# Selective state-space scan, diagonal state-space layer and two mixture-of-experts blocks

A Trainium2 kernel in raw Bass, and a series of changes to it. Each change is traced through the code, then its result is given.

The kernel takes eight sequences of 512 steps through a selective state-space scan, layer norms, two mixture-of-experts blocks and a diagonal state-space layer. Each engine runs a loop of turns in which `weave` issues 128 scan pairs and slips the `pre_a` tasks of the next sequence and the `post` tasks of the previous one between them, each at a fixed slot. ScalarE computes decays into the two-deep PSUM ring `da`, VectorE scans duos of pairs, TensorE multiplies, transposes and sums, and Pool does norm arithmetic and elementwise products. Banks H, G and Y are shared by many matrix products, and `before` turns each product's place in `PE_STEPS` into the `filled` and `drained` counts that hand the bank over. All other order between engines comes from further counting semaphores, so a wait is safe only if its producer does not sit behind it in a circle of queues.

## The inputs

The reference program's inputs, by name, type and shape:

~~~text
L0_attn_a_x: float32 [8, 512, 128]
L0_attn_a_Wi: float32 [128, 512]
L0_attn_a_bi: float32 [512]
L0_attn_a_Wx: float32 [256, 384]
L0_attn_a_bx: float32 [384]
L0_attn_a_Wdt: float32 [64, 256]
L0_attn_a_bdt: float32 [256]
L0_attn_a_A_log: float32 [256, 64]
L0_attn_a_Dp: float32 [256]
L0_attn_a_Wo: float32 [256, 128]
L0_attn_a_bo: float32 [128]
L0_attn_a_gamma: float32 [128]
L0_attn_a_beta: float32 [128]
L0_attn_b_Lambda_re: float32 [64]
L0_attn_b_Lambda_im: float32 [64]
L0_attn_b_B: float32 [64, 128, 2]
L0_attn_b_C: float32 [128, 64, 2]
L0_attn_b_D: float32 [128]
L0_attn_b_log_step: float32 [64, 1]
L0_ffn_Wg: float32 [128, 8]
L0_ffn_W1: float32 [8, 128, 256]
L0_ffn_W2: float32 [8, 128, 256]
L0_ffn_W3: float32 [8, 256, 128]
~~~

## The kernel

This version passes the check below. Parts that the changes do not touch are left out, as marked.

~~~python
from contextlib import ExitStack
import concourse.bass as bass
from concourse import mybir
ALU = mybir.AluOpType
ACT = mybir.ActivationFunctionType
F32 = mybir.dt.float32
BF16 = mybir.dt.bfloat16
I32 = mybir.dt.int32
AX_X = mybir.AxisListType.X
NB, L, D = 8, 512, 128
DI, NS = 256, 64
E, HID = 8, 256
TT = L // 128
PAIRS = DI // 2
HALF = PAIRS // 2
QUADS, PER_QUAD = 4, 16
EPS = 1e-5
LOWEST = -1e30
DUOS, DUO_HALF = PAIRS // 2, PAIRS // 4
D_RING, W_RING, H_RING = 2, 3, 4
CHUNKS, PER_CHUNK = 4, 4
SUM_AT = 6
Y_LAG = 4
ADD_LAG = 1
PI = 3.141592653589793
MOE_AT = {1: 26, 2: 92}
QUARTER_SLOTS = {1: 7, 2: 7}
def tile_at(m, j):
    return QUARTER_SLOTS[m] * j // 4
def output_at(m, e):
    return tile_at(m, 2 * e + 1) + 1 + Y_LAG
S5_AT = MOE_AT[1] + output_at(1, E - 1) + ADD_LAG + 1
GATES_AT, RES_AT = 24, 36
MATRICES_AT = 46
PRE_AT = 61
LN_AT = [PRE_AT - 8, 7, 17, S5_AT, MOE_AT[2] - 10]
RSTD_LAG, NORM_LAG = 4, 6
ROUTE = 14
EARLY_LOADS, LATE_LOADS = 20, 15
GAP_TILE = 2
PE_STEPS = [
    (5, "post", "Y", "z"), (MOE_AT[1] - 1, "post", "Y", "x1T"), (MOE_AT[1], "post", "Y", "lg1"),
    (S5_AT + 8, "post", "Y", "uT"), (S5_AT + 10, "post", "H", "P1"), (S5_AT + 10, "post", "Y", "P2"),
    (S5_AT + 17, "post", "H", "s5"), (S5_AT + 20, "post", "Y", "s5t"),
    (MOE_AT[2] - 2, "post", "Y", "x3T"), (MOE_AT[2], "post", "Y", "lg2"),
] + [(PRE_AT + _n, "pre", _b, _name) for _n, _b, _name in (
    (0, "H", "xnT"), (2, "G", "in0"), (3, "H", "in1"), (5, "G", "in2"), (6, "H", "in3"), (10, "G", "draw"),
    (11, "H", "Bp"), (12, "G", "C0"), (13, "H", "C1"), (16, "G", "dt0"), (17, "H", "dt1"))]
for _m, _s in MOE_AT.items():
    PE_STEPS += [(_s + tile_at(_m, _j), "post", "H", f"h{_m}_{_j}") for _j in range(2 * E)]
    PE_STEPS += [(_s + tile_at(_m, _j) + 1, "post", "G", f"g{_m}_{_j}") for _j in range(2 * E)]
    PE_STEPS += [(_s + output_at(_m, _e), "post", "Y", f"y{_m}_{_e}") for _e in range(E)]
PE_STEPS.sort(key=lambda s: (s[0], s[1] != "post"))
SLOT = {name: slot for slot, _, _, name in PE_STEPS}
BANK = {name: bank for _, _, bank, name in PE_STEPS}
def tile_of(k):
    return k // HALF, (k % HALF) // QUADS, k % QUADS
def before_in_ring(duo, ring):
    return duo - ring if duo >= ring else max(d for d in range(DUOS) if d % ring == duo % ring) - DUOS
def moe_pe(m):
    return sorted([(MOE_AT[m], "lg", 0)] + [(MOE_AT[m] + tile_at(m, j), "h", j) for j in range(2 * E)]
                  + [(MOE_AT[m] + tile_at(m, j) + 1, "g", j) for j in range(2 * E)]
                  + [(MOE_AT[m] + output_at(m, e), "y", e) for e in range(E)], key=lambda s: s[0])
def moe_v(m):
    return sorted([(MOE_AT[m] + tile_at(m, j) + 1, "h", j) for j in range(2 * E)]
                  + [(MOE_AT[m] + tile_at(m, j) + 2, "g", j) for j in range(2 * E)]
                  + [(MOE_AT[m] + output_at(m, e) + 1 + ADD_LAG, "y", e) for e in range(E)], key=lambda s: s[0])
class Turn:
    def __init__(self, b, pre, post, pres, posts):
        self.b, self.pre, self.post, self.pres, self.posts = b, pre, post, pres, posts
    def before(self, name):
        bank = BANK[name]
        steps = [s for s in PE_STEPS if s[2] == bank]
        per = {kind: sum(s[1] == kind for s in steps) for kind in ("pre", "post")}
        here = [s[3] for s in steps if (s[1] == "pre" and self.pre) or (s[1] == "post" and self.post)]
        return 1 + self.pres * per["pre"] + self.posts * per["post"] + here.index(name)
def both(one, other):
    left = [[next(g), g] for g in (one, other)]
    while left:
        first = min(left, key=lambda n: n[0])
        yield first[0]
        first[0] = next(first[1], None)
        left = [n for n in left if n[0] is not None]
def known(n, below):
    return isinstance(n, int) and n < below
def weave(pair, tasks):
    todo = [[t, next(t, None)] for t in tasks]
    for slot in range(PAIRS if pair else 0):
        pair(slot)
        for t in todo:
            while t[1] is not None and t[1] <= slot:
                t[1] = next(t[0], None)
    while any(t[1] is not None for t in todo):
        t = min((t for t in todo if t[1] is not None), key=lambda t: t[1])
        t[1] = next(t[0], None)
def hybrid_kernel(nc, x, Wi, bi, Wx, bx, Wdt, bdt, A_log, Dp, Wo, bo, gamma, beta, Lre, Lim, SB, SC, SD, log_step,
                  Wg, W1, W2, W3, c_ident, c_sel, c_wsum, c_rev, u_rows, out):
    d_rows = nc.dram_tensor("d_rows", (NB, DI, L), F32, kind="Internal").ap()
    b_rows = nc.dram_tensor("b_rows", (NB, NS, L), F32, kind="Internal").ap()
    with ExitStack() as ctx:
        def sb(name, shape, dt=F32):
            return ctx.enter_context(nc.sbuf_tensor(name, shape, dt))
        def sem(name):
            return ctx.enter_context(nc.semaphore(name))
        wi = sb("wi", [128, 2 * DI]); wx = sb("wx", [128, 2, 2 * NS + DI])
        wdt = sb("wdt", [NS, DI]); wo = sb("wo", [128, 2, D]); wg = sb("wg", [128, E])
        w1 = sb("w1", [128, E, HID]); w2 = sb("w2", [128, E, HID]); w3 = sb("w3", [128, E, 2, D])
        ident = sb("ident", [128, 128])
        wsum = sb("wsum", [128, 32])
        rev = sb("rev", [128, E])
        hbi = sb("hbi", [128, 4]); bxd = sb("bxd", [NS, 1]); bxb = sb("bxb", [NS, 1]); bxc = sb("bxc", [128, 2])
        bdts = sb("bdts", [128, 2]); dps_ = sb("dps_", [128, 2]); bcs = sb("bcs", [128, 3, D])
        one_col = sb("one_col", [128, 1]); mhalf = sb("mhalf", [128, TT])
        al = sb("al", [128, 2 * QUADS, PER_QUAD]); nega = al
        s5p = sb("s5p", [128, 3]); s5w = sb("s5w", [128, 32]); s5i = sb("s5i", [128, 1], I32)
        mb = sb("mb", [128, 2, 128]); mc = sb("mc", [128, 2, 128])
        cosT = sb("cosT", [128, L]); sinT = sb("sinT", [128, L]); rT = sb("rT", [128, L]); sdt = sb("sdt", [128, 1])
        xnew = sb("xnew", [128, TT, D]); xn = sb("xn", [128, TT, D]); xnT = sb("xnT", [128, L])
        th = sb("th", [128, 2, L]); vh = sb("vh", [128, 2, L]); spa, du, dl = th, th, vh
        xs = sb("xs", [128, 2, L]); sres = sb("sres", [128, 2, L])
        draw = sb("draw", [NS, L]); btmp = sb("btmp", [NS, L]); cm = sb("cm", [128, 2, L])
        dr = sb("dr", [128, 2, QUADS, L]); ur = sb("ur", [128, 2, QUADS, L]); br = sb("br", [128, PER_QUAD, L])
        cg = sb("cg", [128, 2, L]); xd = sb("xd", [128, 2, L]); resa = sb("resa", [128, TT, D])
        w = sb("w", [128, W_RING, 2, L]); h = sb("h", [128, H_RING, 2, L])
        y3 = sb("y3", [128, 2, L])
        z = sb("z", [128, TT, D]); x1 = sb("x1", [128, TT, D]); nrm = sb("nrm", [128, TT, D]); nT = sb("nT", [128, L])
        bst = sb("bst", [128, 5, TT, 6]); bag = sb("bag", [128, 5, TT, 2]); var = sb("var", [128, 5, TT]); rs = sb("rs", [128, 5, TT]); nm = sb("nm", [128, 5, TT])
        lg = sb("lg", [128, TT, E]); rt = sb("rt", [128, 6, TT, E]); rc = sb("rc", [128, 4, TT])
        tq = sb("tq", [128, 2, L]); sq = sb("sq", [128, 2, L]); aq = sb("aq", [128, 4, L])
        rows, ones1 = aq[0:1, 0, 0:3 * D].rearrange("a (n c) -> a n c", n=3), aq[0:1, 1, 0:128]
        sbt, sct = z[0:NS, 0:2, :].rearrange("p a c -> p (a c)").rearrange("p (h j) -> p h j", j=2), z[:, 2, :].rearrange("p (n j) -> p n j", j=2)
        bb, cc = nrm[0:NS, :, :], x1[:, 0:2, :].rearrange("p j (c n) -> p j c n", c=2)
        zt = [tq[:, 0, :], tq[:, 1, :], sq[:, 0, :], sq[:, 1, :]]
        yT = zt[2]
        banks = {n: ctx.enter_context(nc.psum_tensor("bank" + n, [128, 512], F32)) for n in "HGY"}
        da = [ctx.enter_context(nc.psum_tensor(f"da{j}", [128, 2, 512], F32)) for j in range(D_RING)]
        ys = ctx.enter_context(nc.psum_tensor("ys", [128, 512], F32))
# ... lines 138 to 148 left out
        gate_ready = sem("gate_ready"); skip_ready = sem("skip_ready"); direct_ready = sem("direct_ready"); c_ready = sem("c_ready"); res_ready = sem("res_ready")
        stats_ready = [sem(f"stats_ready{k}") for k in range(5)]; moments_ready = [sem(f"moments_ready{k}") for k in range(5)]; variance_ready = [sem(f"variance_ready{k}") for k in range(5)]
        rstd_ready = [sem(f"rstd_ready{k}") for k in range(5)]; normed = [sem(f"normed{k}") for k in range(5)]
        tanh_ready = sem("tanh_ready"); biased_ready = sem("biased_ready"); abs_ready = sem("abs_ready"); relu_ready = sem("relu_ready"); exp_ready = sem("exp_ready"); log_ready = sem("log_ready")
        inputs_ready = sem("inputs_ready")
# ... lines 154 to 159 left out
        def turns(eng, pre_a, scan, post):
            weave(None, [pre_a(Turn(-1, True, False, 0, 0))])
            scan(Turn(0, True, False, 1, 0))
            with eng.Fori(1, NB - 1) as b:
                scan(Turn(b, True, True, b + 1, b - 1))
            scan(Turn(NB - 1, False, True, NB, NB - 2))
            weave(None, [post(Turn(NB, False, True, NB, NB - 1))])
        def tasks_of(t, pre_a, post, extra=()):
            return ([post(t)] if t.post else []) + ([pre_a(t)] if t.pre else []) + list(extra)
        @block.sync
        def _(sp):
            loaded = []
            def load(dst, src):
                loaded.append(sp.dma_start(dst, src).then_inc(loads if len(loaded) < EARLY_LOADS else late_loads, 16))
            def load_columns(dst, src, at, n):
                for m in range(n):
                    load(dst[:, m:m + 1], src[at + 128 * m:at + 128 * (m + 1)].rearrange("(p a) -> p a", a=1))
# ... lines 177 to 204 left out
            def store_b(t):
                i = t.b + 1
                sp.wait_ge(drained[BANK["Bp"]], t.before("Bp") + 1)
                sp.nop(nofuse=True)
                sp.dma_start(b_rows[i], btmp[:, :]).then_inc(b_stored, 16)
            def store_steps(t, half):
                i = t.b + 1
                for n, rows_ in enumerate((d_rows, u_rows)):
                    if n == 0:
                        sp.wait_ge(drained[BANK[f"dt{half}"]], t.before(f"dt{half}") + 1)
                    else:
                        sp.wait_ge(inputs_ready, 2 * i + half + 1)
                    sp.nop(nofuse=True)
                    sp.dma_start(rows_[i, 128 * half:128 * half + 128, :].rearrange("(i q) t -> q i t", q=QUADS), (dl, du)[n][:, half, :]).then_inc(steps_stored[half], 16)
# ... lines 219 to 238 left out
            def pre_a(t):
                i = t.b + 1
                first = known(t.b, 0)
                if not first:
                    yield PRE_AT - 14
                    sp.wait_ge(normed[0], 4 * i)
                    sp.nop(nofuse=True)
                    sp.dma_start(xnew[:, :, :], x[i].rearrange("(a p) c -> p a c", p=128)).then_inc(x_in, 16)
                yield SLOT["Bp"] + 4
                store_b(t)
                yield HALF + 18
                for chunk in range(CHUNKS if first else 1):
                    load_b(i, chunk)
                yield SLOT["dt1"] + 10
                store_steps(t, 0)
                yield SLOT["dt1"] + 12
                load_steps(i, 0)
                yield SLOT["dt1"] + 14
                store_steps(t, 1)
                if first:
                    load_steps(i, 1)
                else:
                    for chunk in (1, 2):
                        yield HALF + 18 + 16 * chunk
                        load_b(i, chunk)
            def post(t):
                c = t.b - 1
                yield 0
                if not known(c, 1):
                    sp.wait_ge(x_out, 16 * c)
                    sp.nop(nofuse=True)
                sp.dma_start(x1[:, :, :], x[c].rearrange("(a p) c -> p a c", p=128)).then_inc(residual_in, 16)
                yield PAIRS - 1
                sp.wait_ge(sequence_done, c + 1)
                sp.nop(nofuse=True)
                sp.dma_start(out[c].rearrange("(a p) c -> p a c", p=128), x1[:, :, :]).then_inc(x_out, 16)
            def scan(t):
                def pair(k):
                    if k == 0 and not known(t.b, 1):
                        load_b(t.b, CHUNKS - 1)
                        load_steps(t.b, 1)
                weave(pair, tasks_of(t, pre_a, post))
# ... lines 281 to 288 left out
        def _(pe):
            def claim(t, name):
                pe.wait_ge(drained[BANK[name]], t.before(name))
                return banks[BANK[name]]
            def is_filled(t, name, ins):
                ins.then_inc(filled[BANK[name]], 1)
            def turn_tiles(t, name, src):
                p = claim(t, name)
                for a in range(TT):
                    ins = nc.tensor.transpose(p[:, a * 128:(a + 1) * 128], src(a), ident[:, :])
                is_filled(t, name, ins)
# ... lines 300 to 315 left out
            def pre_a(t):
                i = t.b + 1
                yield SLOT["xnT"]
                pe.wait_ge(normed[0], 4 * i + 4)
                turn_tiles(t, "xnT", lambda a: xn[:, a, :])
                for m in range(4):
                    yield SLOT[f"in{m}"]
                    p = claim(t, f"in{m}")
                    if m == 0:
                        pe.wait_ge(drained[BANK["xnT"]], t.before("xnT") + 1)
                    is_filled(t, f"in{m}", nc.tensor.matmul(p[:, :], wi[:, m * 128:(m + 1) * 128], xnT[:, :],
                                                            start=True, stop=True))
                for name, lhs in (("draw", lambda k: wx[:, k, 0:NS]), ("Bp", lambda k: wx[:, k, NS:2 * NS]),
                                  ("C0", lambda k: wx[:, k, 2 * NS:2 * NS + 128]),
                                  ("C1", lambda k: wx[:, k, 2 * NS + 128:2 * NS + 256])):
                    yield SLOT[name]
                    p = claim(t, name)
                    if name == "draw":
                        for m in range(2):
                            pe.wait_ge(drained[BANK[f"in{m}"]], t.before(f"in{m}") + 1)
                    o = p[0:NS, :] if name in ("draw", "Bp") else p[:, :]
                    for k in range(2):
                        ins = nc.tensor.matmul(o, lhs(k), xs[:, k, :], start=(k == 0), stop=(k == 1))
                    is_filled(t, name, ins)
                for m in range(2):
                    yield SLOT[f"dt{m}"]
                    p = claim(t, f"dt{m}")
                    if m == 0:
                        pe.wait_ge(drained[BANK["draw"]], t.before("draw") + 1)
                    is_filled(t, f"dt{m}", nc.tensor.matmul(p[:, :], wdt[:, m * 128:(m + 1) * 128], draw[:, :],
                                                            start=True, stop=True))
# ... lines 347 to 374 left out
            def post(t):
                c = t.b - 1
                yield SLOT["z"]
                p = claim(t, "z")
                pe.wait_ge(ys_taken, 2 * c + 2)
                for a in range(TT):
                    for k in range(2):
                        ins = nc.tensor.matmul(p[:, a * 128:(a + 1) * 128], y3[:, k, a * 128:(a + 1) * 128], wo[:, k, :],
                                               start=(k == 0), stop=(k == 1))
                is_filled(t, "z", ins)
                yield from moe(t, 1)
                yield SLOT["uT"]
                pe.wait_ge(normed[3], 4 * c + 4)
                turn_tiles(t, "uT", lambda a: nrm[:, a, :])
                yield SLOT["P1"]
                for k, name in enumerate(("P1", "P2")):
                    p = claim(t, name)
                    if k == 0:
                        pe.wait_ge(drained[BANK["uT"]], t.before("uT") + 1)
                    is_filled(t, name, nc.tensor.matmul(p[:, :], mb[:, k, :], nT[:, :], start=True, stop=True))
                yield SLOT["s5"]
                p = claim(t, "s5")
                pe.wait_ge(real_ready, c + 1)
                nc.tensor.matmul(p[:, :], mc[:, 0, :], zt[0], start=True, stop=False)
                pe.wait_ge(drained[BANK["P2"]], t.before("P2") + 1)
                is_filled(t, "s5", nc.tensor.matmul(p[:, :], mc[:, 1, :], zt[1], start=False, stop=True))
                yield SLOT["s5t"]
                pe.wait_ge(drained[BANK["s5"]], t.before("s5") + 1)
                turn_tiles(t, "s5t", lambda a: yT[:, a * 128:(a + 1) * 128])
                yield from moe(t, 2)
# ... lines 405 to 414 left out
                def pair(k):
                    if k % 4 == SUM_AT % 4 and k >= SUM_AT:
                        sum_states((k - SUM_AT) // 4)
                def tail():
                    yield PAIRS
                    for group in range((PAIRS - 1 - SUM_AT) // 4 + 1, PAIRS // 4):
                        sum_states(group)
# ... lines 422 to 424 left out
        def _(act):
            A = nc.scalar.activation
            def got(t, name):
                act.wait_ge(filled[BANK[name]], t.before(name) + 1)
                return banks[BANK[name]]
            def copy_out(t, name, dst, src=None, func=ACT.Copy, **kw):
                p = got(t, name)
                A(dst, p[:, :] if src is None else src(p), func, **kw).then_inc(drained[BANK[name]], 1)
# ... lines 433 to 444 left out
            def normalize(k, i, at, src, dst):
                yield at + NORM_LAG
                act.wait_ge(rstd_ready[k], 3 * i + 3)
                for a in range(TT):
                    A(dst[:, a, :], src[:, a, :], ACT.Identity, bias=nm[:, k, a:a + 1], scale=rs[:, k, a:a + 1]).then_inc(normed[k], 1)
            def pre_a(t):
                i = t.b + 1
                yield from normalize(0, i, LN_AT[0], xnew, xn)
                yield SLOT["xnT"] + 1
                copy_out(t, "xnT", xnT[:, :])
                for m in range(4):
                    yield SLOT[f"in{m}"] + 1
                    p = got(t, f"in{m}")
                    if m >= 2:
                        act.wait_ge(drained[BANK[f"in{m - 2}"]], t.before(f"in{m - 2}") + 1)
                    elif not known(i, 1):
                        act.wait_ge(steps_stored[m], 32 * i)
                    A(th[:, m % 2, :], p[:, :], ACT.Tanh, bias=hbi[:, m:m + 1], scale=0.5).then_inc(tanh_ready, 1)
                    A(p[:, :], p[:, :], ACT.Identity, bias=hbi[:, m:m + 1], scale=0.5).then_inc(biased_ready, 1)
                yield SLOT["draw"] + 1
                copy_out(t, "draw", draw[:, :], lambda p: p[0:NS, :], ACT.Identity, bias=bxd[:, 0:1])
                yield SLOT["Bp"] + 1
                if not known(i, 1):
                    act.wait_ge(b_stored, 16 * i)
                    act.wait_ge(gate_ready, 2 * i)
                copy_out(t, "Bp", btmp[:, :], lambda p: p[0:NS, :], ACT.Identity, bias=bxb[:, 0:1])
                for m in range(2):
                    yield SLOT[f"C{m}"] + 1
                    copy_out(t, f"C{m}", cm[:, m, :], None, ACT.Identity, bias=bxc[:, m:m + 1])
                for m in range(2):
                    yield SLOT[f"dt{m}"] + 1
                    p = got(t, f"dt{m}")
                    act.wait_ge(drained[BANK[f"in{m + 2}"]], t.before(f"in{m + 2}") + 1)
                    A(spa[:, m, :], p[:, :], ACT.Abs, bias=bdts[:, m:m + 1]).then_inc(abs_ready, 1)
                    A(p[:, :], p[:, :], ACT.Relu, bias=bdts[:, m:m + 1]).then_inc(relu_ready, 1)
                yield SLOT["dt1"] + 2
                act.wait_ge(abs_ready, 2 * i + 2)
                A(spa[:, :, :], spa[:, :, :], ACT.Exp, scale=-1.0).then_inc(exp_ready, 1)
                yield SLOT["dt1"] + 4
                act.wait_ge(exp_ready, i + 1)
                A(spa[:, :, :], spa[:, :, :], ACT.Ln, bias=one_col[:, 0:1]).then_inc(log_ready, 1)
            def moe(t, m):
                c = t.b - 1
                yield SLOT[f"x{2 * m - 1}T"] + 1
                copy_out(t, f"x{2 * m - 1}T", nT[:, :])
                for j in range(2 * E):
                    yield SLOT[f"h{m}_{j}"] + 1
                    p = got(t, f"h{m}_{j}")
                    if j >= 2:
                        act.wait_ge(drained[BANK[f"h{m}_{j - 2}"]], t.before(f"h{m}_{j - 2}") + 1)
                    A(tq[:, j % 2, :], p[:, :], ACT.Tanh, scale=0.5).then_inc(hidden_tanh_ready, 1)
                    if j == GAP_TILE:
                        act.wait_ge(gap_ready, 2 * c + m)
                        A(rc[:, 2, :], rc[:, 3, :], ACT.Tanh, scale=0.5).then_inc(gap_tanh_ready, 1)
            def post(t):
                c = t.b - 1
                yield from normalize(1, c, LN_AT[1], z, nrm)
                yield from normalize(2, c, LN_AT[2], x1, nrm)
                yield from moe(t, 1)
                yield from normalize(3, c, LN_AT[3], x1, nrm)
                yield SLOT["uT"] + 1
                copy_out(t, "uT", nT[:, :])
                yield from normalize(4, c, LN_AT[4], x1, nrm)
                yield from moe(t, 2)
            def skips(t):
                b = t.b
                for half in range(2):
                    yield GATES_AT + 3 * half
                    if half == 0 and not known(b, 1):
                        act.wait_ge(ys_taken, 2 * b)
                    A(xd[:, half, :], xs[:, half, :], ACT.Copy, scale=dps_[:, half:half + 1]).then_inc(skip_ready, 1)
            def scan(t):
                def pair(k):
# ... lines 518 to 523 left out
                    A(da[duo % D_RING][:, k % 2, 1:L], dr[:, half, q, 1:L], ACT.Exp,
                      scale=nega[:, QUADS * half + q, n:n + 1]).then_inc(decay_ready, 1)
                weave(pair, [skips(t)] + tasks_of(t, pre_a, post, [diagonal_setup()] if known(t.b, 1) else []))
            turns(act, pre_a, scan, post)
        @block.gpsimd
        def _(pool):
            G = nc.gpsimd
            def rstd(k, i, at):
                yield at
                pool.wait_ge(variance_ready[k], i + 1)
                G.tensor_tensor(rs[:, k, :], var[:, k, :], mhalf[:, :], ALU.pow).then_inc(rstd_ready[k], 1)
                pool.wait_ge(rstd_ready[k], 3 * i + 1)
                G.tensor_tensor(nm[:, k, :], bag[:, k, :, 0], rs[:, k, :], ALU.mult).then_inc(rstd_ready[k], 1)
                pool.wait_ge(rstd_ready[k], 3 * i + 2)
                G.tensor_scalar(nm[:, k, :], nm[:, k, :], -1.0, None, ALU.mult).then_inc(rstd_ready[k], 1)
            pool.wait_ge(loads, 16 * EARLY_LOADS)
            pool.wait_ge(late_loads, 16 * LATE_LOADS)
            flat3 = w3[:, :, :, :].rearrange('p e k c -> p (e k c)')
            G.tensor_scalar(flat3, flat3, 0.25, None, ALU.mult).then_inc(outputs_scaled, 1)
            pool.wait_ge(setup_done, 1)
            def pre_a(t):
                i = t.b + 1
                yield from rstd(0, i, LN_AT[0] + RSTD_LAG)
                for half in range(2):
                    yield SLOT["dt1"] + 11 + 2 * half
                    if half == 0:
                        for m in range(4):
                            pool.wait_ge(drained[BANK[f"in{m}"]], t.before(f"in{m}") + 1)
                    pool.wait_ge(drained[BANK[f"dt{half}"]], t.before(f"dt{half}") + 1)
                    G.tensor_tensor(du[:, half, :], dl[:, half, :], xs[:, half, :], ALU.mult).then_inc(inputs_ready, 1)
            def post(t):
                c = t.b - 1
                yield from rstd(1, c, LN_AT[1] + RSTD_LAG)
                pool.wait_ge(residual_in, 16 * c + 16)
                G.tensor_tensor(x1[:, :, :], x1[:, :, :], bcs[:, 2:3, :].to_broadcast([128, TT, D]), ALU.add).then_inc(shifted_ready, 1)
                yield LN_AT[1] + NORM_LAG + 3
                pool.wait_ge(normed[1], 4 * c + 4)
                G.tensor_tensor(nrm[:, :, :], nrm[:, :, :], bcs[:, 1:2, :].to_broadcast([128, TT, D]), ALU.mult).then_inc(scaled_ready, 1)
                pool.wait_ge(scaled_ready, c + 1)
                pool.wait_ge(shifted_ready, c + 1)
                G.tensor_tensor(x1[:, :, :], nrm[:, :, :], x1[:, :, :], ALU.add).then_inc(x1_ready, 1)
                yield from rstd(2, c, LN_AT[2] + RSTD_LAG)
                yield from rstd(3, c, LN_AT[3] + RSTD_LAG)
                yield from rstd(4, c, LN_AT[4] + RSTD_LAG)
            def gates(t):
                b = t.b
# ... lines 570 to 582 left out
                pool.wait_ge(normed[0], 4 * b + 4)
                G.tensor_tensor(resa[:, :, :], xn[:, :, :], bcs[:, 0:1, :].to_broadcast([128, TT, D]), ALU.add).then_inc(res_ready, 1)
            def scan(t):
                def pair(k):
# ... lines 587 to 602 left out
        def _(v):
            V = nc.vector
            step = [0]
            def got(t, name):
                v.wait_ge(filled[BANK[name]], t.before(name) + 1)
                return banks[BANK[name]]
            def drain(name, ins):
                ins.then_inc(drained[BANK[name]], 1)
            def chain(ins):
                step[0] += 1
                ins.then_inc(setup_chain, 1)
                v.wait_ge(setup_chain, step[0])
            chain(V.memset(one_col[:, :], 1.0))
            chain(V.memset(mhalf[:, :], -0.5))
            chain(V.memset(ones1, 1.0))
            v.sem_inc(ones_ready, 1)
            v.wait_ge(loads, 16 * EARLY_LOADS)
            chain(V.tensor_scalar(hbi[:, :], hbi[:, :], 0.5, None, ALU.mult))
            for j in range(D_RING):
                chain(V.memset(da[j][:, :, 0:1], 0.0))
            chain(V.tensor_reduce(wsum[:, :], ident[:, :].rearrange("p (i j) -> p i j", j=QUADS), AX_X, ALU.add))
            v.wait_ge(setup_a, 1)
            chain(V.tensor_scalar(nega[:, :, :], al[:, :, :], -1.0, None, ALU.mult))
            v.wait_ge(rows_spread, 1)
            chain(V.tensor_copy(bcs[:, :, :].rearrange("p n c -> p (n c)"), banks["H"][:, 0:3 * D]))
            for n in "HG":
                v.sem_inc(drained[n], 1)
            v.sem_inc(setup_done, 1)
            def diagonal_setup():
                S = lambda n: s5w[:, n:n + 1]
# ... lines 633 to 691 left out
                while n < L:
                    yield 22 + 2 * n.bit_length()
                    chain(V.tensor_scalar(rT[:, 0:n], sinT[:, 0:n], s_, None, ALU.mult))
                    chain(V.scalar_tensor_tensor(cosT[:, n:2 * n], cosT[:, 0:n], c_, rT[:, 0:n], ALU.mult, ALU.subtract))
                    chain(V.tensor_scalar(rT[:, 0:n], cosT[:, 0:n], s_, None, ALU.mult))
                    chain(V.scalar_tensor_tensor(sinT[:, n:2 * n], sinT[:, 0:n], c_, rT[:, 0:n], ALU.mult, ALU.add))
                    yield 23 + 2 * n.bit_length()
                    chain(V.tensor_tensor(S(19), s_, s_, ALU.mult))
                    chain(V.tensor_tensor(S(20), c_, s_, ALU.mult))
                    chain(V.tensor_tensor(S(21), c_, c_, ALU.mult))
                    chain(V.tensor_tensor(c_, S(21), S(19), ALU.subtract))
                    chain(V.tensor_scalar(s_, S(20), 2.0, None, ALU.mult))
                    n *= 2
                chain(V.tensor_scalar(rT[:, :], cosT[:, :], 0.0, er, ALU.mult, ALU.add))
                yield MATRICES_AT + 2
                v.wait_ge(matrices_turned, 1)
                chain(V.tensor_copy(mb[:, :, :].rearrange("p n c -> p (n c)"), banks["Y"][:, 0:256]))
                chain(V.tensor_copy(mc[:, :, :].rearrange("p n c -> p (n c)"), banks["Y"][:, 256:512]))
                v.sem_inc(drained["Y"], 1)
            def moments(k, i, at, src):
                yield at
                for a in range(TT):
                    ins = V.bn_stats(bst[:, k, a, :], src[:, a, :]).then_inc(stats_ready[k], 1)
                v.wait_ge(stats_ready[k], 4 * i + 4)
                v.nop(nofuse=True)
                for a in range(TT):
                    ins = V.bn_aggr(bag[:, k, a, :], bst[:, k, a, :]).then_inc(moments_ready[k], 1)
                v.wait_ge(moments_ready[k], 4 * i + 4)
                V.tensor_scalar(var[:, k, :], bag[:, k, :, 1], EPS, None, ALU.add).then_inc(variance_ready[k], 1)
            def pre_a(t):
                i = t.b + 1
                yield LN_AT[0]
                v.wait_ge(x_in, 16 * i + 16)
                yield from moments(0, i, LN_AT[0], xnew)
                for m in range(4):
                    yield SLOT[f"in{m}"] + 2
                    if m == 0 and not known(i, 1):
                        v.wait_ge(gate_ready, 2 * i)
                        v.wait_ge(direct_ready, 2 * i)
                    v.wait_ge(tanh_ready, 4 * i + m + 1)
                    v.wait_ge(biased_ready, 4 * i + m + 1)
                    dst = xs[:, m, :] if m < 2 else sres[:, m - 2, :]
                    drain(f"in{m}", V.scalar_tensor_tensor(dst, th[:, m % 2, :], 1.0, banks[BANK[f"in{m}"]][:, :], ALU.add, ALU.mult))
                for m in range(2):
                    yield SLOT["dt1"] + 7 + 2 * m
                    v.wait_ge(relu_ready, 2 * i + m + 1)
                    v.wait_ge(log_ready, i + 1)
                    drain(f"dt{m}", V.tensor_tensor(dl[:, m, :], spa[:, m, :], banks[BANK[f"dt{m}"]][:, :], ALU.add))
                for m in range(2):
                    v.wait_ge(drained[BANK[f"C{m}"]], t.before(f"C{m}") + 1)
                v.sem_inc(c_ready, 1)
            def take_sums(b, half, t, at):
                yield at
                v.wait_ge(summed, PAIRS // 4 * b + HALF // 4 * (half + 1))
                v.wait_ge(gate_ready, 2 * b + half + 1)
                v.wait_ge(direct_ready, 2 * b + half + 1)
                if half == 0 and t.post:
                    v.wait_ge(filled[BANK["z"]], t.before("z") + 1)
                V.tensor_tensor(ys[:, :], ys[:, :], cg[:, half, :], ALU.mult).then_inc(sums_gated, 1)
                yield at + 1
                v.wait_ge(sums_gated, 2 * b + half + 1)
                V.tensor_tensor(y3[:, half, :], ys[:, :], xd[:, half, :], ALU.add).then_inc(ys_taken, 1)
            def routing(t, m):
                c = t.b - 1
                yield SLOT[f"lg{m}"] + 1
                p = got(t, f"lg{m}")
                done = [0]
                r0 = ROUTE * (2 * c + m - 1)
                def link(ins):
                    done[0] += 1
                    ins.then_inc(routed, 1)
                    v.wait_ge(routed, r0 + done[0])
                def R(n):
                    if n in (1, 3, 5):
                        return rt[:, n, :, :]
                    return p[:, TT * E * (n + 1):TT * E * (n + 2)].rearrange("p (a e) -> p a e", e=E)
                largest = [rc[:, 0, :], p[:, 256:256 + TT], rc[:, 1, :]]
                spread = lambda ap: ap.unsqueeze(2).to_broadcast([128, TT, E])
                revb = rev[:, :].unsqueeze(1).to_broadcast([128, TT, E])
                logits = p[:, 0:TT * E].rearrange("p (a e) -> p a e", e=E)
                src = logits
                for n in range(2):
                    link(V.tensor_reduce(largest[n], src, AX_X, ALU.max))
                    link(V.tensor_tensor(R(0), src, spread(largest[n]), ALU.is_equal))
                    link(V.tensor_tensor(R(0), R(0), revb, ALU.mult))
                    yield SLOT[f"lg{m}"] + 2 + 2 * n
                    link(V.tensor_reduce(largest[2], R(0), AX_X, ALU.max))
                    link(V.tensor_tensor(R(1 + n), R(0), spread(largest[2]), ALU.is_equal))
                    if n == 0:
                        link(V.scalar_tensor_tensor(R(3), R(1), LOWEST, logits, ALU.mult, ALU.add))
                        src = R(3)
                        yield SLOT[f"lg{m}"] + 3
                V.tensor_tensor(rc[:, 3, :], largest[1], largest[0], ALU.subtract).then_inc(gap_ready, 1)
                link(V.tensor_tensor(R(4), R(2), R(1), ALU.subtract))
                link(V.tensor_tensor(R(5), R(2), R(1), ALU.add))
                yield SLOT[f"lg{m}"] + 6
                v.wait_ge(gap_tanh_ready, 2 * c + m)
                link(V.tensor_tensor(R(4), R(4), spread(rc[:, 2, :]), ALU.mult))
                drain(f"lg{m}", V.tensor_tensor(rt[:, 0, :, :], R(4), R(5), ALU.add))
                v.wait_ge(drained[BANK[f"lg{m}"]], t.before(f"lg{m}") + 1)
                assert done[0] == ROUTE, done[0]
            def moe_tiles(t, m):
                c = t.b - 1
                n0 = (TT - 1) * E * (2 * c + m - 1)
                for slot, name, n in moe_v(m):
                    yield slot
                    if name == "h":
                        p = got(t, f"h{m}_{n}")
                        v.wait_ge(hidden_tanh_ready, 4 * E * c + 2 * E * (m - 1) + n + 1)
                        drain(f"h{m}_{n}", V.scalar_tensor_tensor(sq[:, n % 2, :], tq[:, n % 2, :], 1.0, p[:, :],
                                                                  ALU.add, ALU.mult))
                    elif name == "g":
                        p = got(t, f"g{m}_{n}")
# ... lines 805 to 808 left out
                    else:
                        p = got(t, f"y{m}_{n}")
                        if n == 0:
                            v.wait_ge(drained[BANK[f"lg{m}"]], t.before(f"lg{m}") + 1)
                        if n >= 1:
                            v.wait_ge(added, n0 + (TT - 1) * n)
                            v.wait_ge(drained["Y"], t.before(f"y{m}_{n - 1}") + 1)
                        for a in range(TT):
                            ins = V.scalar_tensor_tensor(x1[:, a, :], p[:, a * 128:(a + 1) * 128], rt[:, 0, a, n:n + 1],
                                                         x1[:, a, :], ALU.mult, ALU.add)
                            if a < TT - 1:
                                ins.then_inc(added, 1)
                        drain(f"y{m}_{n}", ins)
                v.wait_ge(added, n0 + (TT - 1) * E)
                v.wait_ge(drained["Y"], t.before(f"y{m}_{E - 1}") + 1)
            def post(t):
                c = t.b - 1
                yield from take_sums(c, 1, t, 2)
                yield SLOT["z"] + 2
                p = got(t, "z")
                v.wait_ge(res_ready, c + 1)
                drain("z", V.tensor_tensor(z[:, :, :].rearrange("p a c -> p (a c)"), p[:, :],
                                           resa[:, :, :].rearrange("p a c -> p (a c)"), ALU.add))
                v.wait_ge(drained[BANK["z"]], t.before("z") + 1)
                yield from moments(1, c, LN_AT[1], z)
                yield LN_AT[2]
                v.wait_ge(x1_ready, c + 1)
                yield from moments(2, c, LN_AT[2], x1)
                yield from both(moe_tiles(t, 1), routing(t, 1))
                flat = lambda ap: ap[:, :, :].rearrange("p a c -> p (a c)")
                yield from moments(3, c, LN_AT[3], x1)
                yield SLOT["P1"] + 1
                p1, p2 = got(t, "P1"), got(t, "P2")
                drain("P1", V.tensor_tensor(zt[2], p1[:, :], cosT[:, :], ALU.mult))
                V.tensor_tensor(p2[:, :], p2[:, :], sinT[:, :], ALU.mult).then_inc(sin_ready, 1)
                yield SLOT["P1"] + 2
                v.wait_ge(drained[BANK["P1"]], t.before("P1") + 1)
                v.wait_ge(sin_ready, c + 1)
                V.tensor_tensor(p2[:, :], zt[2], p2[:, :], ALU.add).then_inc(turned_ready, 1)
                yield SLOT["P1"] + 3
                v.wait_ge(turned_ready, c + 1)
                V.tensor_tensor_scan(p2[:, :], rT[:, :], p2[:, :], 0.0, ALU.mult, ALU.add).then_inc(diagonal_scanned, 1)
                yield SLOT["P1"] + 4
                v.wait_ge(diagonal_scanned, c + 1)
                V.tensor_tensor(zt[0], p2[:, :], cosT[:, :], ALU.mult).then_inc(real_ready, 1)
                yield SLOT["P1"] + 5
                drain("P2", V.tensor_tensor(zt[1], p2[:, :], sinT[:, :], ALU.mult))
                yield SLOT["s5"] + 1
                p = got(t, "s5")
                drain("s5", V.scalar_tensor_tensor(yT[:, :], nT[:, :], sdt[:, 0:1], p[:, :], ALU.mult, ALU.add))
                yield SLOT["s5t"] + 1
                p = got(t, "s5t")
                drain("s5t", V.tensor_tensor(flat(x1), flat(x1), p[:, :], ALU.add))
                v.wait_ge(drained[BANK["s5t"]], t.before("s5t") + 1)
                yield from moments(4, c, LN_AT[4], x1)
                yield from both(moe_tiles(t, 2), routing(t, 2))
                v.sem_inc(sequence_done, 1)
            def scan(t):
                def pair(k):
# ... lines 868 to 874 left out
                    V.tensor_tensor_scan(h[:, duo % H_RING, :, :].rearrange("p a t -> p (a t)"),
                                         da[duo % D_RING][:, :, :].rearrange("p a t -> p (a t)"),
                                         w[:, duo % W_RING, :, :].rearrange("p a t -> p (a t)"), 0.0,
                                         ALU.mult, ALU.add).then_inc(scanned, 1)
                weave(pair, [take_sums(t.b, 0, t, HALF + SUM_AT - 1)]
                      + tasks_of(t, pre_a, post, [diagonal_setup()] if known(t.b, 1) else []))
            turns(v, pre_a, scan, post)
_INS = ['L0_attn_a_x', 'L0_attn_a_Wi', 'L0_attn_a_bi', 'L0_attn_a_Wx', 'L0_attn_a_bx', 'L0_attn_a_Wdt', 'L0_attn_a_bdt',
# ... lines 883 to 885 left out
def kernel(**inputs):
# ... lines 887 to 899 left out
    for name, a in [(n, inputs[n]) for n in _INS] + list(constants.items()):
        a = _np.ascontiguousarray(a)
        arrays[f"in_{name}_dram"] = a
        args.append(nc.dram_tensor(f"in_{name}_dram", a.shape, _mybir.dt.from_np(a.dtype), kind="ExternalInput").ap())
    args.append(nc.dram_tensor("u_rows", (8, 256, 512), _mybir.dt.float32, kind="Internal").ap())
    args.append(nc.dram_tensor("out_0_dram", (8, 512, 128), _mybir.dt.float32, kind="ExternalOutput").ap())
# ... lines 906 to 909 left out
~~~

## The check

Each version is built for the chip and then run in the instruction-level simulator with its race detector on. The run must end, and the outputs must be finite and agree with the reference within bounds. A version can fail by a data race (a PSUM bank conflict among them), a semaphore race, a deadlock, NaN or inf, wrong values, a read of memory that it has not written, or a refusal by the build. The simulator fills memory that was never written with NaN and refuses most reads of bytes that still belong to an earlier tile.

## Change 1, to the kernel above

~~~diff
--- before.py
+++ after.py
@@ -110,7 +110,7 @@
         rev = sb("rev", [128, E])
         hbi = sb("hbi", [128, 4]); bxd = sb("bxd", [NS, 1]); bxb = sb("bxb", [NS, 1]); bxc = sb("bxc", [128, 2])
         bdts = sb("bdts", [128, 2]); dps_ = sb("dps_", [128, 2]); bcs = sb("bcs", [128, 3, D])
-        one_col = sb("one_col", [128, 1]); mhalf = sb("mhalf", [128, TT])
+        one_col = sb("one_col", [128, 1]); mhalf = sb("mhalf", [128, TT]); minus = sb("minus", [128, TT])
         al = sb("al", [128, 2 * QUADS, PER_QUAD]); nega = al
         s5p = sb("s5p", [128, 3]); s5w = sb("s5w", [128, 32]); s5i = sb("s5i", [128, 1], I32)
         mb = sb("mb", [128, 2, 128]); mc = sb("mc", [128, 2, 128])
@@ -535,7 +535,7 @@
                 pool.wait_ge(rstd_ready[k], 3 * i + 1)
                 G.tensor_tensor(nm[:, k, :], bag[:, k, :, 0], rs[:, k, :], ALU.mult).then_inc(rstd_ready[k], 1)
                 pool.wait_ge(rstd_ready[k], 3 * i + 2)
-                G.tensor_scalar(nm[:, k, :], nm[:, k, :], -1.0, None, ALU.mult).then_inc(rstd_ready[k], 1)
+                G.tensor_tensor(nm[:, k, :], nm[:, k, :], minus[:, :], ALU.mult).then_inc(rstd_ready[k], 1)
             pool.wait_ge(loads, 16 * EARLY_LOADS)
             pool.wait_ge(late_loads, 16 * LATE_LOADS)
             flat3 = w3[:, :, :, :].rearrange('p e k c -> p (e k c)')
@@ -614,6 +614,7 @@
                 v.wait_ge(setup_chain, step[0])
             chain(V.memset(one_col[:, :], 1.0))
             chain(V.memset(mhalf[:, :], -0.5))
+            chain(V.memset(minus[:, :], -1.0))
             chain(V.memset(ones1, 1.0))
             v.sem_inc(ones_ready, 1)
             v.wait_ge(loads, 16 * EARLY_LOADS)
@@ -774,13 +775,13 @@
                     link(V.tensor_reduce(largest[n], src, AX_X, ALU.max))
                     link(V.tensor_tensor(R(0), src, spread(largest[n]), ALU.is_equal))
                     link(V.tensor_tensor(R(0), R(0), revb, ALU.mult))
-                    yield SLOT[f"lg{m}"] + 2 + 2 * n
+                    yield SLOT[f"lg{m}"] + 1 + 2 * n
                     link(V.tensor_reduce(largest[2], R(0), AX_X, ALU.max))
                     link(V.tensor_tensor(R(1 + n), R(0), spread(largest[2]), ALU.is_equal))
                     if n == 0:
                         link(V.scalar_tensor_tensor(R(3), R(1), LOWEST, logits, ALU.mult, ALU.add))
                         src = R(3)
-                        yield SLOT[f"lg{m}"] + 3
+                        yield SLOT[f"lg{m}"] + 2
                 V.tensor_tensor(rc[:, 3, :], largest[1], largest[0], ALU.subtract).then_inc(gap_ready, 1)
                 link(V.tensor_tensor(R(4), R(2), R(1), ALU.subtract))
                 link(V.tensor_tensor(R(5), R(2), R(1), ALU.add))
~~~

The change replaces the immediate -1.0 multiply in Pool's `rstd` with a multiply by a new buffer `minus`, filled in VectorE's setup, and moves three `routing` yields one slot earlier. Two things are to be checked: whether `minus` is fully written and ordered by `setup_done` before `rstd` reads it, and whether `routing` at its new slots, interleaved with `moe_tiles`, waits only on work already able to finish.

`minus` is [128, TT], and `chain(V.memset(minus[:, :], -1.0))` fills all of it. `chain` raises `step[0]`, increments `setup_chain` and waits for that count, so the fill has completed before VectorE goes on to `v.sem_inc(setup_done, 1)`. Pool passes `pool.wait_ge(setup_done, 1)` before any `rstd` runs. The new multiply takes two four-column operands and still gives the third `rstd_ready` increment, so the `3 * i + 3` in `normalize` holds.

With `SLOT["lg1"]` = 26, the routing parts now run at slots 27, 27, 28, 29 and 32. Between the moved yields the only waits are those of `link`, each on the VectorE instruction just issued. The tile steps that `both` places first at 27 to 29 use ScalarE's Tanh of tiles 0 and 1, queued at 27 and 28. ScalarE's `gap_ready` wait comes at slot 30, after its tile-2 Tanh, and VectorE has queued the gap by 29. The wait for `gap_tanh_ready` stays at 32. For `lg2` all slots lie 66 later.

Verdict: it passes the check.

Result: the version passed the check.

## Change 2, on top of change 1

~~~diff
--- before.py
+++ after.py
@@ -775,17 +775,17 @@
                     link(V.tensor_reduce(largest[n], src, AX_X, ALU.max))
                     link(V.tensor_tensor(R(0), src, spread(largest[n]), ALU.is_equal))
                     link(V.tensor_tensor(R(0), R(0), revb, ALU.mult))
-                    yield SLOT[f"lg{m}"] + 1 + 2 * n
+                    yield SLOT[f"lg{m}"] + 2 + 2 * n
                     link(V.tensor_reduce(largest[2], R(0), AX_X, ALU.max))
                     link(V.tensor_tensor(R(1 + n), R(0), spread(largest[2]), ALU.is_equal))
                     if n == 0:
                         link(V.scalar_tensor_tensor(R(3), R(1), LOWEST, logits, ALU.mult, ALU.add))
                         src = R(3)
-                        yield SLOT[f"lg{m}"] + 2
+                        yield SLOT[f"lg{m}"] + 3
                 V.tensor_tensor(rc[:, 3, :], largest[1], largest[0], ALU.subtract).then_inc(gap_ready, 1)
                 link(V.tensor_tensor(R(4), R(2), R(1), ALU.subtract))
                 link(V.tensor_tensor(R(5), R(2), R(1), ALU.add))
-                yield SLOT[f"lg{m}"] + 6
+                yield SLOT[f"lg{m}"] + 5
                 v.wait_ge(gap_tanh_ready, 2 * c + m)
                 link(V.tensor_tensor(R(4), R(4), spread(rc[:, 2, :]), ALU.mult))
                 drain(f"lg{m}", V.tensor_tensor(rt[:, 0, :, :], R(4), R(5), ALU.add))
@@ -824,7 +824,7 @@
                 v.wait_ge(drained["Y"], t.before(f"y{m}_{E - 1}") + 1)
             def post(t):
                 c = t.b - 1
-                yield from take_sums(c, 1, t, 2)
+                yield from take_sums(c, 1, t, 1)
                 yield SLOT["z"] + 2
                 p = got(t, "z")
                 v.wait_ge(res_ready, c + 1)
~~~

The change returns three `routing` yields to later slots, moves its `gap_tanh_ready` wait one slot earlier, and starts `take_sums` for the second half at slot 1. Two things are to be checked: whether ScalarE can signal `gap_tanh_ready` without needing VectorE work queued behind that wait, and whether `summed`, `gate_ready` and `direct_ready` can reach the counts `take_sums` awaits without later VectorE scans.

ScalarE reaches `GAP_TILE` at slot 26 + 3 + 1 = 30. It issues the tile-2 Tanh, waits for `gap_ready`, then issues the gap's Tanh. VectorE drained tile 0 at slot 27. At 30 its tile-2 step waits for that tile's fill and for the Tanh that precedes ScalarE's gap wait, and routing then writes the gap. ScalarE's `pair(30)` reuses the `da` buffer of duo 13, pairs 26 and 27. All of this VectorE work stands ahead of the new wait at slot 31.

`take_sums(c, 1, t, 1)` needs `summed` at 32c + 32. TensorE queues groups 0 to 30 at k = 6 to 126 and group 31 in `tail`, all in sequence c's own turn, and they sum states whose scans VectorE queued there too. `gate_ready` and `direct_ready` must reach 2c + 2. For c up to 6, VectorE already waited for those counts before `in0` in that turn, where `i` is c + 1. For c = 7 the last `weave` has no pair function, so no later scan exists.

Verdict: it passes the check.

Result: the version passed the check.

## Change 3, to the kernel above

~~~diff
--- before.py
+++ after.py
@@ -40,7 +40,7 @@
 GAP_TILE = 2
 PE_STEPS = [
     (5, "post", "Y", "z"), (MOE_AT[1] - 1, "post", "Y", "x1T"), (MOE_AT[1], "post", "Y", "lg1"),
-    (S5_AT + 8, "post", "Y", "uT"), (S5_AT + 10, "post", "H", "P1"), (S5_AT + 10, "post", "Y", "P2"),
+    (S5_AT + 8, "post", "Y", "uT"), (S5_AT + 10, "post", "H", "P1"), (S5_AT + 10, "post", "G", "P2"),
     (S5_AT + 17, "post", "H", "s5"), (S5_AT + 20, "post", "Y", "s5t"),
     (MOE_AT[2] - 2, "post", "Y", "x3T"), (MOE_AT[2], "post", "Y", "lg2"),
 ] + [(PRE_AT + _n, "pre", _b, _name) for _n, _b, _name in (
@@ -110,7 +110,7 @@
         rev = sb("rev", [128, E])
         hbi = sb("hbi", [128, 4]); bxd = sb("bxd", [NS, 1]); bxb = sb("bxb", [NS, 1]); bxc = sb("bxc", [128, 2])
         bdts = sb("bdts", [128, 2]); dps_ = sb("dps_", [128, 2]); bcs = sb("bcs", [128, 3, D])
-        one_col = sb("one_col", [128, 1]); mhalf = sb("mhalf", [128, TT])
+        one_col = sb("one_col", [128, 1]); mhalf = sb("mhalf", [128, TT]); minus = sb("minus", [128, TT])
         al = sb("al", [128, 2 * QUADS, PER_QUAD]); nega = al
         s5p = sb("s5p", [128, 3]); s5w = sb("s5w", [128, 32]); s5i = sb("s5i", [128, 1], I32)
         mb = sb("mb", [128, 2, 128]); mc = sb("mc", [128, 2, 128])
~~~

The change moves the `P2` product from bank Y to bank G and declares a buffer `minus` that nothing uses. Two things are to be checked: whether VectorE can reach its drain of `P2` without needing work that TensorE or ScalarE queue behind `draw`, the next claim on bank G, and whether the `filled` and `drained` counts from `before` match the real order on banks G and Y.

TensorE fills `P2` at slot 69, and VectorE works on it in place until `drain("P2", ...)` at `SLOT["P1"] + 5`, slot 74. TensorE claims `draw` on the same bank at slot 71. ScalarE copies `draw` out at slot 72 and waits there for its fill. `weave` calls `pair(slot)` before that slot's tasks, so ScalarE's decay for pair 73 is queued behind this copy. VectorE's scan of duo 36 reads both halves of its `da` buffer, pairs 72 and 73, and stands ahead of the drain at 74.

In the first turn with both phases bank G runs sixteen `g1` tiles, `in0`, `in2`, `P2`, `draw`, which is also the claim order. `t.before("draw")` is 1 + 2·5 + 19 = 30, and that includes the drain of `P2`. Bank Y passes consistently from `uT` to `s5t`, and the unused `minus` is harmless.

The counts are therefore right, but the queues close a circle: TensorE's `draw` needs VectorE's slot 74, VectorE's scan needs ScalarE's pair 73, and ScalarE needs `draw`.

Verdict: it deadlocks.

Result: the version deadlocked.

~~~text
DeadlockException: Deadlock detected!
simulate(): machine quiescent with 8 timeline(s) still parked — deadlock:
  Core 0: ACT waits for PE, PE waits for DVE, DVE waits for ACT.
  The program has branches, so an instruction said to be still to come may never run.
  Core 0: ACT is stuck at I-2984 (Activation, kernel.py:432): filledG (Sem101) is 30 and must be >= 31. PE I-733 (Matmult, kernel.py:363) adds 1 on each pass of its loop, and PE is stuck in that loop at I-1079; 103 more instructions would add to it.
  Core 0: PE is stuck at I-1079 (EventSemaphore, just before kernel.py:338): drainedG (Sem104) is 29 and must be >= 30. DVE I-5322 (TensorTensor, kernel.py:808) adds 1 on each pass of its loop, and DVE is stuck in that loop at I-5930; 103 more instructions would add to it.
[cut]
~~~

## Change 4, on top of change 1

~~~diff
--- before.py
+++ after.py
@@ -556,7 +556,7 @@
                 yield from rstd(1, c, LN_AT[1] + RSTD_LAG)
                 pool.wait_ge(residual_in, 16 * c + 16)
                 G.tensor_tensor(x1[:, :, :], x1[:, :, :], bcs[:, 2:3, :].to_broadcast([128, TT, D]), ALU.add).then_inc(shifted_ready, 1)
-                yield LN_AT[1] + NORM_LAG + 3
+                yield LN_AT[1] + NORM_LAG + 4
                 pool.wait_ge(normed[1], 4 * c + 4)
                 G.tensor_tensor(nrm[:, :, :], nrm[:, :, :], bcs[:, 1:2, :].to_broadcast([128, TT, D]), ALU.mult).then_inc(scaled_ready, 1)
                 pool.wait_ge(scaled_ready, c + 1)
@@ -734,7 +734,7 @@
                     dst = xs[:, m, :] if m < 2 else sres[:, m - 2, :]
                     drain(f"in{m}", V.scalar_tensor_tensor(dst, th[:, m % 2, :], 1.0, banks[BANK[f"in{m}"]][:, :], ALU.add, ALU.mult))
                 for m in range(2):
-                    yield SLOT["dt1"] + 7 + 2 * m
+                    yield SLOT["dt1"] + 6 + m
                     v.wait_ge(relu_ready, 2 * i + m + 1)
                     v.wait_ge(log_ready, i + 1)
                     drain(f"dt{m}", V.tensor_tensor(dl[:, m, :], spa[:, m, :], banks[BANK[f"dt{m}"]][:, :], ALU.add))
@@ -775,13 +775,13 @@
                     link(V.tensor_reduce(largest[n], src, AX_X, ALU.max))
                     link(V.tensor_tensor(R(0), src, spread(largest[n]), ALU.is_equal))
                     link(V.tensor_tensor(R(0), R(0), revb, ALU.mult))
-                    yield SLOT[f"lg{m}"] + 1 + 2 * n
+                    yield SLOT[f"lg{m}"] + 2 + 2 * n
                     link(V.tensor_reduce(largest[2], R(0), AX_X, ALU.max))
                     link(V.tensor_tensor(R(1 + n), R(0), spread(largest[2]), ALU.is_equal))
                     if n == 0:
                         link(V.scalar_tensor_tensor(R(3), R(1), LOWEST, logits, ALU.mult, ALU.add))
                         src = R(3)
-                        yield SLOT[f"lg{m}"] + 2
+                        yield SLOT[f"lg{m}"] + 3
                 V.tensor_tensor(rc[:, 3, :], largest[1], largest[0], ALU.subtract).then_inc(gap_ready, 1)
                 link(V.tensor_tensor(R(4), R(2), R(1), ALU.subtract))
                 link(V.tensor_tensor(R(5), R(2), R(1), ALU.add))
~~~

The change delays Pool's scaling of `nrm` by one slot, moves VectorE's two `dl` additions earlier, and returns three `routing` yields to later slots. Two things are to be checked: whether Pool can signal `x1_ready` without needing scans that VectorE queues behind its wait at `LN_AT[2]`, and whether `log_ready` and `relu_ready` can arrive at the earlier `dl` slots without later VectorE work.

Pool's scaling moves to slot 7 + 6 + 4 = 17, and VectorE waits for `x1_ready` at `LN_AT[2]`, also 17. `weave` calls `pair(17)` before the tasks of slot 17, so both stand behind the same pairs 0 to 17, which are the whole duos 0 to 8. The decays of those duos come from ScalarE, whose `normed[1]` is queued at 13 and whose next step that depends on `x1` is `normalize(2, ...)` at 23. Pool's `x1_ready` thus needs `normed[1]` and its own `shifted_ready` and `scaled_ready`, and no scan of duo 9 or later.

The `dl` additions run at 84 and 85. ScalarE queues the two Relu steps at 78 and 79, Exp at 80 and Ln at 82; Exp and Ln wait on ScalarE's own `abs_ready` and `exp_ready`. TensorE's `dt1` at 78 needs the drain of `s5`, which VectorE queues at 77. ScalarE's `pair(82)` reuses duo 39's `da` buffer, pairs 78 and 79.

Routing writes the gap at 30, when ScalarE waits for it, and needs the Tanh at 32.

Verdict: it passes the check.

Result: the version passed the check.
